# A change to a kernel

A Trainium2 kernel in Tile for eight cores. Each change is traced through the code before it is run; then its result is given, and at the end why.

## The inputs

From the reference program:

~~~python
kernel_name = 'mk_prb_d1_jaxref_r4_0970cb'
_drawn_inputs = setup_float32
def setup_float32(seed: int=0):
    np.random.seed(seed)
    _w = jnp.asarray
    def _L0_attn_setup():
        import jax, jax.numpy as jnp
        import numpy as np
        B, L, D = (2, 512, 256)
        H, HD = (16, 64)
        LD = 64
        key = jax.random.key(0)
        ks = jax.random.split(key, 6)
        s = lambda fan_in: 1.0 / np.sqrt(fan_in)
        x_bld = jax.random.normal(ks[0], (B, L, D), dtype=jnp.float32)
        Wq = jax.random.normal(ks[1], (D, H, HD), dtype=jnp.float32) * s(D)
        Wkv_down = jax.random.normal(ks[2], (D, LD), dtype=jnp.float32) * s(D)
        Wk_up = jax.random.normal(ks[3], (LD, H, HD), dtype=jnp.float32) * s(LD)
        Wv_up = jax.random.normal(ks[4], (LD, H, HD), dtype=jnp.float32) * s(LD)
        Wout = jax.random.normal(ks[5], (H, HD, D), dtype=jnp.float32) * s(H * HD)
        return {'x_bld': x_bld, 'Wq': Wq, 'Wkv_down': Wkv_down, 'Wk_up': Wk_up, 'Wv_up': Wv_up, 'Wout': Wout}
    _L0_attn_in = _L0_attn_setup()
    def _L0_ffn_setup():
        import jax, jax.numpy as jnp
        import numpy as np
        D_MODEL = 256
        key = jax.random.key(0)
        k_x, k_w, k_a1, k_a2 = jax.random.split(key, 4)
        x = jax.random.normal(k_x, (4, 512, D_MODEL), dtype=jnp.float32)
        weight = jax.random.normal(k_w, (D_MODEL, D_MODEL), dtype=jnp.float32) * 0.02
        aux_weight1 = jax.random.normal(k_a1, (D_MODEL, D_MODEL), dtype=jnp.float32) * 0.02
        aux_weight2 = jax.random.normal(k_a2, (D_MODEL, D_MODEL), dtype=jnp.float32) * 0.02
        bias = jnp.zeros((D_MODEL,), dtype=jnp.float32)
        return {'x': x, 'weight': weight, 'aux_weight1': aux_weight1, 'aux_weight2': aux_weight2, 'bias': bias}
    _L0_ffn_in = _L0_ffn_setup()
    _d = {'L0_attn_x_bld': _L0_attn_in['x_bld'], 'L0_attn_Wq': _L0_attn_in['Wq'], 'L0_attn_Wkv_down': _L0_attn_in['Wkv_down'], 'L0_attn_Wk_up': _L0_attn_in['Wk_up'], 'L0_attn_Wv_up': _L0_attn_in['Wv_up'], 'L0_attn_Wout': _L0_attn_in['Wout'], 'L0_ffn_weight': _L0_ffn_in['weight'], 'L0_ffn_aux_weight1': _L0_ffn_in['aux_weight1'], 'L0_ffn_aux_weight2': _L0_ffn_in['aux_weight2'], 'L0_ffn_bias': _L0_ffn_in['bias']}
    _x0 = _d['L0_attn_x_bld']
    _d['L0_attn_x_bld'] = jax.random.normal(jax.random.fold_in(jax.random.key(0), 1), (8, 1024, 256), dtype=_x0.dtype)
    del _x0
    return _d
def setup_float32(seed=0):
    import zlib
    import numpy as np
    out = dict(_drawn_inputs(seed))
    spreads = {'L0_ffn_bias': (0.0, 0.1)}
    factors = {}
    for name, (base, spread) in spreads.items():
        noise = np.random.default_rng([zlib.crc32(name.encode()), seed]).standard_normal(out[name].shape)
        drawn = base * np.exp(spread * noise) if base else spread * noise
        out[name] = jnp.asarray(drawn.astype(out[name].dtype))
    for name, factor in factors.items():
        out[name] = (out[name] * factor).astype(out[name].dtype)
    return out
def setup_inputs():
    return {k: jnp.asarray(v).astype(jnp.bfloat16) for k, v in setup_float32(0).items()}
~~~

## The kernel

This version passes the check below.

~~~python
from contextlib import ExitStack
import concourse.tile as tile
from concourse import bass, mybir
from concourse.libnrt import PhysicalAddress
from concourse.replica_groups import get_dma_mask_from_physical, logical_to_physical_core_id
BF = mybir.dt.bfloat16
F32 = mybir.dt.float32
ACT = mybir.ActivationFunctionType
ALU = mybir.AluOpType
ET = mybir.EngineType
AX = mybir.AxisListType
NC = 4
ORDER = (3, 2, 1, 0)
LAST = ORDER[-1]
R_LO, R_HI = 1e-30, 1e18
WIDE = (3, 2)
def input_shard_spec():
    return {"L0_attn_x_bld": (("core_a", "core_b", "hbm"), None, None)}
def kernel(tc, ins, outs):
    nc = tc.nc
    x = ins["L0_attn_x_bld"]
    out = outs[0]
    msgs = [[2 * c, 2 * c + 1] for c in ORDER[:-1]] + [[2 * LAST], [2 * LAST + 1]]
    with tc.sbuf_pool(name="const", bufs=1) as cp:
        recv = [cp.tile([128, 8, 256 * len(m) + (8 if m is msgs[-1] else 0)], BF, name=f"recv{i}")
                for i, m in enumerate(msgs)]
        recvx = cp.tile([128, 8, 2048], BF, name="recvx")
        flags = recv[NC][:, :, 256:264]
        nc.gpsimd.memset(flags, 1.0)
        with (
            tc.sbuf_pool(name="pp", bufs=9) as pp,
            tc.psum_pool(name="ps", bufs=1) as sps,
            tc.psum_pool(name="po", bufs=1) as ops,
            tc.psum_pool(name="pm", bufs=1) as mps,
            tc.collective(replica_groups=[list(range(8))], shared_outs=[r[:] for r in recv] + [recvx[:]],
                          sems=NC + 2) as cc,
            tc.manual_schedule(engines={ET.PE, ET.Activation, ET.DVE, ET.Pool}),
        ):
            t = body(tc, nc, cc, ins, x, out, recv, recvx, cp, pp, sps, ops, mps)
        guard(tc, nc, cp, out, recv[NC], recvx, t)
def guard(tc, nc, cp, out, last, recvx, t):
    lim = cp.tile([128, 4], F32, name="lim")
    bad = cp.tile([128, 1], F32, name="bad")
    one = cp.tile([128, 1], F32, name="one")
    cnt = cp.tile([1, 1], mybir.dt.int32, name="cnt")
    f = last[:, :, 256:264]
    nc.vector.memset(one[:], 1.0)
    nc.vector.tensor_reduce(out=lim[:, 0:1], in_=f[:, :, 0:4], axis=AX.XY, op=ALU.min)
    nc.vector.tensor_reduce(out=lim[:, 1:2], in_=f[:, :, 4:8], axis=AX.XY, op=ALU.max)
    nc.vector.tensor_scalar(out=lim[:, 2:3], in0=lim[:, 0:1], scalar1=R_LO, scalar2=None, op0=ALU.is_ge)
    nc.vector.scalar_tensor_tensor(out=bad[:], in0=lim[:, 1:2], scalar=R_HI, in1=lim[:, 2:3], op0=ALU.is_le, op1=ALU.mult)
    with tc.psum_pool(name="pg", bufs=1) as gps:
        pc = gps.tile([1, 1], F32, name="pc")
        nc.tensor.matmul(pc[:], lhsT=bad[:], rhs=one[:], start=True, stop=True)
        nc.vector.tensor_copy(out=cnt[:], in_=pc[:])
    good = nc.values_load(cnt[0:1, 0:1], skip_runtime_bounds_check_because="only compared, never an address")
    with tc.If(good < 128):
        exact(tc, nc, out, recvx, t)
def exact(tc, nc, out, recvx, t):
    with (
        tc.sbuf_pool(name="fb", bufs=1) as fp,
        tc.psum_pool(name="fs", bufs=1) as fs,
        tc.psum_pool(name="fm", bufs=1) as fm,
    ):
        ident, wqk, wvo, wd_sb, wf, bias_sb = t["ident"], t["wqk"], t["wvo"], t["wd_sb"], t["wf"], t["bias_sb"]
        nc.vector.tensor_copy(out=recvx[:, 0, :], in_=t["x_sb"][:].rearrange("p a b -> p (a b)"))
        xw = fp.tile([128, 1, 2048], BF, name="xw")
        xn = fp.tile([128, 256], BF, name="fxn")
        xnT, latT, lat_aug, xf = t["xnT"], t["latT"], t["lat_aug"], t["xf"]
        st = fp.tile([128, 6], F32, name="fst")
        mv = fp.tile([128, 2], F32, name="fmv")
        rs = fp.tile([128, 1], F32, name="frs")
        yacc = fp.tile([128, 8, 256], F32, name="yacc")
        wj = fp.tile([128, 2, 1, 128], BF, name="wj")
        wvj = fp.tile([128, 1, 256], BF, name="wvj")
        qj = fp.tile([128, 1024], BF, name="qj")
        ss = fp.tile([128, 1024], F32, name="ss")
        nm = fp.tile([128, 1], F32, name="nm")
        p = fp.tile([128, 1024], BF, name="fp")
        pT = fp.tile([128, 128], BF, name="fpT")
        r = fp.tile([128, 1], F32, name="fr")
        on = fp.tile([128, 128], BF, name="fon")
        oT = fp.tile([128, 128], BF, name="foT")
        hb = fp.tile([128, 256], F32, name="fhb")
        ob = fp.tile([128, 8, 256], BF, name="ob")
        with tc.For_i(0, 8, 1) as b:
            nc.vector.tensor_copy(out=xw[:], in_=recvx[:, bass.ds(b, 1), :])
            for i in range(8):
                xt = xw[:, 0, i * 256:(i + 1) * 256]
                nc.vector.bn_stats(out=st[:], in_=xt)
                nc.vector.bn_aggr(out=mv[:], in_=st[:])
                nc.gpsimd.tensor_scalar_add(rs[:], mv[:, 1:2], 1e-5)
                nc.gpsimd.tensor_tensor(out=rs[:], in0=rs[:], in1=t["nhalf"][:, 0:1], op=ALU.pow)
                nc.vector.tensor_scalar(out=xn[:], in0=xt, scalar1=mv[:, 0:1], scalar2=rs[:], op0=ALU.subtract,
                                        op1=ALU.mult)
                tok = slice(i * 128, (i + 1) * 128)
                for c in range(2):
                    pt = fm.tile([128, 128], BF, name="t")
                    nc.tensor.transpose(pt[:], xn[:, c * 128:(c + 1) * 128], ident[:])
                    nc.vector.tensor_copy(out=xnT[:, c, tok], in_=pt[:])
                pl = fm.tile([128, 256], F32, name="m")
                for c in range(2):
                    nc.tensor.matmul(pl[:, 0:128], lhsT=wd_sb[:, c].rearrange("p a l -> p (a l)"), rhs=xnT[:, c, tok],
                                     start=(c == 0), stop=(c == 1))
                nc.vector.tensor_copy(out=latT[:, tok], in_=pl[:, 0:128])
                pl = fm.tile([128, 256], F32, name="m")
                for c in range(2):
                    nc.tensor.matmul(pl[:, 0:64], lhsT=xnT[:, c, tok], rhs=wd_sb[:, c, 0, :], start=(c == 0), stop=(c == 1))
                nc.vector.tensor_copy(out=lat_aug[:, i, 0:64], in_=pl[:, 0:64])
                pl = fm.tile([128, 256], F32, name="m")
                for c in range(2):
                    nc.tensor.matmul(pl[:], lhsT=xnT[:, c, tok], rhs=wf[:, c, :], start=(c == 0), stop=(c == 1))
                nc.vector.tensor_add(hb[:], pl[:], bias_sb[:])
                nc.scalar.activation(out=hb[:], in_=hb[:], func=ACT.Tanh)
                nc.vector.tensor_add(yacc[:, i, :], hb[:], xt)
            with tc.For_i(0, 8, 1) as j:
                nc.vector.tensor_copy(out=wj[:], in_=wqk[:, :, bass.ds(j, 1), :])
                nc.vector.tensor_copy(out=wvj[:], in_=wvo[:, bass.ds(j, 1), :])
                for i in range(4):
                    pl = fm.tile([128, 256], F32, name="m")
                    for c in range(2):
                        nc.tensor.matmul(pl[:], lhsT=wj[:, c, 0, :], rhs=xnT[:, c, i * 256:(i + 1) * 256],
                                         start=(c == 0), stop=(c == 1))
                    nc.vector.tensor_copy(out=qj[:, i * 256:(i + 1) * 256], in_=pl[:])
                for qt in range(8):
                    nk = (qt + 1) * 128
                    for s in range(2):
                        h = slice(s * 64, s * 64 + 64)
                        sp = fs.tile([128, 1024], F32, name="sp")
                        for k0 in range(0, nk, 512):
                            k1 = min(nk, k0 + 512)
                            nc.tensor.matmul(sp[:, k0:k1], lhsT=qj[h, qt * 128:(qt + 1) * 128], rhs=latT[h, k0:k1],
                                             start=True, stop=True)
                        nc.scalar.activation(out=ss[:, 0:nk], in_=sp[:, 0:nk], func=ACT.Copy, scale=0.125)
                        nc.gpsimd.affine_select(out=ss[:, nk - 128:nk], in_=ss[:, nk - 128:nk], pattern=[[-1, 128]],
                                                compare_op=ALU.is_ge, fill=-3.0e38, base=0, channel_multiplier=1)
                        nc.vector.tensor_reduce(out=nm[:], in_=ss[:, 0:nk], axis=AX.X, op=ALU.max, negate=True)
                        nc.scalar.activation(out=p[:, 0:nk], in_=ss[:, 0:nk], func=ACT.Exp, bias=nm[:])
                        po = fm.tile([128, 65], F32, name="o")
                        for kb in range(qt + 1):
                            pt = fm.tile([128, 128], BF, name="t")
                            nc.tensor.transpose(pt[:], p[:, kb * 128:(kb + 1) * 128], ident[:])
                            nc.vector.tensor_copy(out=pT[:], in_=pt[:])
                            nc.tensor.matmul(po[:], lhsT=pT[:], rhs=lat_aug[:, kb, :], start=(kb == 0), stop=(kb == qt))
                        nc.vector.reciprocal(out=r[:], in_=po[:, 64:65])
                        nc.vector.tensor_scalar_mul(on[:, h], po[:, 0:64], r[:])
                    pt = fm.tile([128, 128], BF, name="t")
                    nc.tensor.transpose(pt[:], on[:], ident[:])
                    nc.vector.tensor_copy(out=oT[:], in_=pt[:])
                    pl = fm.tile([128, 256], F32, name="m")
                    nc.tensor.matmul(pl[:], lhsT=oT[:], rhs=wvj[:, 0, :], start=True, stop=True)
                    nc.vector.tensor_add(yacc[:, qt, :], pl[:], yacc[:, qt, :])
            nc.vector.tensor_copy(out=ob[:], in_=yacc[:])
            nc.sync.dma_start(out=out[bass.ds(b, 1)].rearrange("b (t p) d -> p (b t) d", p=128), in_=ob[:])
def body(tc, nc, cc, ins, x, out, recv, recvx, cp, pp, sps, ops, mps):
    warm = cp.tile([128, 512], BF, name="warm")
    nc.vector.memset(warm[:], 0.0)
    x_sb = cp.tile([128, 8, 256], BF, name="x_sb")
    xr = x[0].rearrange("(t p) d -> p t d", p=128)
    kw_sb = cp.tile([64, 1024], BF, name="kw_sb")
    wv_sb = cp.tile([64, 1024], BF, name="wv_sb")
    wq_sb = cp.tile([128, 2, 1024], BF, name="wq_sb")
    wqr = ins["L0_attn_Wq"].rearrange("(c p) h k -> p c (h k)", p=128)
    wd_sb = cp.tile([128, 2, 2, 64], BF, name="wd_sb")
    wdr = ins["L0_attn_Wkv_down"].rearrange("(c p) l -> p c l", p=128)
    wo_sb = cp.tile([128, 8, 256], BF, name="wo_sb")
    w1_sb = cp.tile([128, 2, 256], BF, name="w1_sb")
    w2_sb = cp.tile([128, 2, 256], BF, name="w2_sb")
    w3_sb = cp.tile([128, 2, 256], BF, name="w3_sb")
    bias_sb = cp.tile([128, 256], BF, name="bias_sb")
    ident = cp.tile([128, 128], BF, name="ident")
    def ld_x(i, eng):
        eng.dma_start(out=x_sb[:, 2 * i:2 * i + 2, :], in_=xr[:, 2 * i:2 * i + 2, :])
    ld_x(3, nc.sync)
    nc.scalar.dma_start(out=kw_sb[:], in_=ins["L0_attn_Wk_up"].rearrange("c h k -> c (h k)"))
    ld_x(0, nc.sync)
    nc.scalar.dma_start(out=wq_sb[:, :, 0:512], in_=wqr[:, :, 0:512])
    ld_x(1, nc.sync)
    nc.scalar.dma_start(out=wd_sb[:, :, 0, :], in_=wdr)
    ld_x(2, nc.sync)
    nc.sync.dma_start(out=wq_sb[:, :, 512:1024], in_=wqr[:, :, 512:1024])
    nc.sync.dma_start(out=wv_sb[:], in_=ins["L0_attn_Wv_up"].rearrange("c h k -> c (h k)"))
    nc.sync.dma_start(out=wo_sb[:], in_=ins["L0_attn_Wout"].rearrange("(j s) k o -> (s k) j o", s=2))
    nc.sync.dma_start(out=w1_sb[:], in_=ins["L0_ffn_weight"].rearrange("(c p) o -> p c o", p=128))
    nc.sync.dma_start(out=w2_sb[:], in_=ins["L0_ffn_aux_weight1"].rearrange("(c p) o -> p c o", p=128))
    nc.sync.dma_start(out=w3_sb[:], in_=ins["L0_ffn_aux_weight2"].rearrange("(c p) o -> p c o", p=128))
    nc.sync.dma_start(out=bias_sb[:], in_=ins["L0_ffn_bias"][None, :].to_broadcast([128, 256]))
    nhalf = cp.tile([128, 2], F32, name="nhalf")
    nc.gpsimd.memset(nhalf[:], -0.5)
    nc.gpsimd.memset(ident[:], 1.0)
    nc.gpsimd.affine_select(out=ident[:], in_=ident[:], pattern=[[-1, 128]], compare_op=ALU.is_equal,
                            fill=0.0, base=0, channel_multiplier=1)
    wkbd = cp.tile([128, 8, 128], BF, name="wkbd")
    wvbd = cp.tile([128, 8, 128], BF, name="wvbd")
    nc.vector.memset(wkbd[:], 0.0)
    nc.vector.memset(wvbd[:], 0.0)
    lat_aug = cp.tile([128, 8, 65], BF, name="lat_aug")
    nc.vector.memset(lat_aug[:, :, 64:65], 1.0)
    flip = [0]
    def stage(shape, dt):
        flip[0] += 1
        n = ("m", "s0", "o", "s1", "s2")[flip[0] % 5]
        return {"m": mps, "o": ops, "s2": s2ps}.get(n, sps).tile(shape, dt, name=n)
    bank = ["m"]
    def misc(shape, dt):
        return {"m": mps, "o": ops}.get(bank[0], late_pool[0]).tile(shape, dt, name=bank[0])
    late_pool = [None]
    wide = ExitStack()
    s2ps = wide.enter_context(tc.psum_pool(name="ps2", bufs=1))
    narrow = ExitStack()
    def split_slot():
        wide.close()
        late_pool[0] = narrow.enter_context(tc.psum_pool(name="pl", bufs=1))
    st = cp.tile([128, 8, 6], F32, name="st")
    mv = cp.tile([128, 8, 2], F32, name="mv")
    rstd = cp.tile([128, 8, 1], F32, name="rstd")
    xn = cp.tile([128, 8, 256], BF, name="xn")
    xnT = cp.tile([128, 2, 1024], BF, name="xnT")
    def ln_stats(i):
        for t in (2 * i, 2 * i + 1):
            nc.vector.bn_stats(out=st[:, t, :], in_=x_sb[:, t, :])
            nc.vector.bn_aggr(out=mv[:, t, :], in_=st[:, t, :])
        t2 = slice(2 * i, 2 * i + 2)
        nc.gpsimd.tensor_scalar_add(rstd[:, t2, :], mv[:, t2, 1:2], 1e-5)
        nc.gpsimd.tensor_tensor(out=rstd[:, t2, :], in0=rstd[:, t2, :], in1=nhalf[:, :, None], op=ALU.pow)
    def ln_norm(i, eng):
        for t in (2 * i, 2 * i + 1):
            eng.tensor_scalar(out=xn[:, t, :], in0=x_sb[:, t, :], scalar1=mv[:, t, 0:1],
                              scalar2=rstd[:, t, :], op0=ALU.subtract, op1=ALU.mult)
    def evac(eng, out_, in_):
        if eng == "A":
            nc.scalar.copy(out=out_, in_=in_)
        else:
            nc.vector.tensor_copy(out=out_, in_=in_)
    def xn_t(i, alloc, eng):
        pt = alloc([128, 2, 2, 128], BF)
        for c in range(2):
            for k in range(2):
                nc.tensor.transpose(pt[:, c, k, :], xn[:, 2 * i + k, c * 128:(c + 1) * 128], ident[:])
        evac(eng, xnT[:, :, i * 256:(i + 1) * 256], pt[:].rearrange("p c k q -> p c (k q)"))
    wqT = cp.tile([128, 8, 2, 128], BF, name="wqT")
    wqk = cp.tile([128, 2, 8, 128], BF, name="wqk")
    wvo = cp.tile([128, 8, 256], BF, name="wvo")
    w12T = cp.tile([128, 2, 256], BF, name="w12T")
    w1T = cp.tile([128, 2, 256], BF, name="w1T")
    wf = cp.tile([128, 2, 256], BF, name="wf")
    xf = cp.tile([128, 8, 256], F32, name="xf")
    def kv_t(dst, src, alloc, engs):
        pt = alloc([128, 8, 64], BF)
        for j in range(8):
            nc.tensor.transpose(pt[:, j, :], src[:, j * 128:(j + 1) * 128], ident[0:64, 0:64])
        for a in range(2):
            for s in range(2):
                h = slice(s * 64, s * 64 + 64)
                evac(engs[a], dst[h, 4 * a:4 * a + 4, h], pt[h, 4 * a:4 * a + 4, :])
    def wq_t(jj, alloc, eng):
        pt = alloc([128, 2, 2, 128], BF)
        for k in range(2):
            for c in range(2):
                nc.tensor.transpose(pt[:, k, c, :], wq_sb[:, c, (2 * jj + k) * 128:(2 * jj + k + 1) * 128], ident[:])
        evac(eng, wqT[:, 2 * jj:2 * jj + 2].rearrange("p a b c -> p (a b c)"), pt[:].rearrange("p a b c -> p (a b c)"))
    def wqk_mm(half, c, alloc, eng):
        pw = alloc([128, 4, 128], F32)
        for i in range(4):
            j = 4 * half + i
            nc.tensor.matmul(pw[:, i, :], lhsT=wqT[:, j, c, :], rhs=wkbd[:, j, :], start=True, stop=True)
        evac(eng, wqk[:, c, 4 * half:4 * half + 4, :], pw[:])
    latT = cp.tile([128, 1024], BF, name="latT")
    def lat(i, alloc, engs):
        pl = alloc([128, 384], F32)
        q = slice(i * 256, i * 256 + 256)
        for c in range(2):
            nc.tensor.matmul(pl[:, 0:256], lhsT=wd_sb[:, c, :, :].rearrange("p a l -> p (a l)"),
                             rhs=xnT[:, c, q], start=(c == 0), stop=(c == 1))
        for k in range(2):
            t = 2 * i + k
            for c in range(2):
                nc.tensor.matmul(pl[:, 256 + 64 * k:320 + 64 * k], lhsT=xnT[:, c, t * 128:(t + 1) * 128],
                                 rhs=wd_sb[:, c, 0, :], start=(c == 0), stop=(c == 1))
        evac(engs[0], latT[:, q], pl[:, 0:256])
        evac(engs[1], lat_aug[:, 2 * i:2 * i + 2, 0:64], pl[:, 256:384].rearrange("p (a b) -> p a b", a=2))
    def wvo_mm(i, eng="D"):
        pw = misc([128, 2, 256], F32)
        for k in range(2):
            nc.tensor.matmul(pw[:, k, :], lhsT=wvbd[:, 2 * i + k, :], rhs=wo_sb[:, 2 * i + k, :], start=True, stop=True)
        evac(eng, wvo[:, 2 * i:2 * i + 2], pw[:])
    def w1_t():
        pt = misc([128, 2, 2, 128], BF)
        for c in range(2):
            for k in range(2):
                nc.tensor.transpose(pt[:, k, c, :], w1_sb[:, c, k * 128:(k + 1) * 128], ident[:])
        nc.vector.tensor_copy(out=w1T[:].rearrange("p a b -> p (a b)"), in_=pt[:].rearrange("p a b c -> p (a b c)"))
    def wf_mm(dst, lh, rh):
        pw = misc([128, 2, 256], F32)
        for m in range(2):
            for c in range(2):
                nc.tensor.matmul(pw[:, m, :], lhsT=lh[:, c, m * 128:(m + 1) * 128], rhs=rh[:, c, :],
                                 start=(c == 0), stop=(c == 1))
        nc.vector.tensor_copy(out=dst[:], in_=pw[:])
    hbs = {}
    def ffn_a(i):
        pf = misc([128, 2, 256], F32)
        for k in range(2):
            for c in range(2):
                t = 2 * i + k
                nc.tensor.matmul(pf[:, k, :], lhsT=xnT[:, c, t * 128:(t + 1) * 128], rhs=wf[:, c, :],
                                 start=(c == 0), stop=(c == 1))
        hbs[i] = cp.tile([128, 2, 256], F32, name=f"hb{i}")
        nc.vector.tensor_add(hbs[i][:], pf[:], bias_sb[:, None, :].to_broadcast([128, 2, 256]))
    def ffn_b(i):
        nc.scalar.activation(out=hbs[i][:], in_=hbs[i][:], func=ACT.Tanh)
        nc.gpsimd.tensor_add(xf[:, 2 * i:2 * i + 2, :], hbs[i][:], x_sb[:, 2 * i:2 * i + 2, :])
    qT = cp.tile([128, NC, 8, 256], BF, name="qT")
    def qproj(c, j, eng="D", alloc=misc):
        pq = alloc([128, 2, 256], F32)
        for i in range(2):
            for k in range(2):
                nc.tensor.matmul(pq[:, i, :], lhsT=wqk[:, k, j + i, :], rhs=xnT[:, k, c * 256:(c + 1) * 256],
                                 start=(k == 0), stop=(k == 1))
        evac(eng, qT[:, c, j:j + 2, :], pq[:])
    rall = cp.tile([128, NC, 8, 2, 2], F32, name="rall")
    outt = cp.tile([128, NC, 2, 256], BF, name="outt")
    on2 = [cp.tile([128, 2, 8, 128], BF, name=f"on{i}") for i in range(2)]
    oT2 = [cp.tile([128, 8, 256], BF, name=f"oT{i}") for i in range(2)]
    ons = {c: on2[ORDER.index(c) % 2] for c in range(NC)}
    oTs = {c: oT2[ORDER.index(c) % 2] for c in range(NC)}
    outl = cp.tile([128, 264], BF, name="outl")
    lims = outl[:, 256:264]
    def y_half(c, qb):
        py = misc([128, 256], F32)
        for j in range(8):
            nc.tensor.matmul(py[:], lhsT=oTs[c][:, j, qb * 128:(qb + 1) * 128], rhs=wvo[:, j, :],
                             start=(j == 0), stop=(j == 7))
        nc.vector.tensor_add(outt[:, c, qb], py[:], xf[:, 2 * c + qb, :])
    def send(ci, c, tt):
        lo, hi = tt[0] - 2 * c, tt[-1] - 2 * c + 1
        for arm in tc.SwitchCoreId([ET.Pool, ET.SP], n=128):
            me = arm.logical % 8
            base = arm.logical - me
            dst = logical_to_physical_core_id(base, arm.node_id_4)
            dpa = PhysicalAddress.from_phys(dst, node_id=arm.node_id_4)
            if me == 0:
                orr = out.rearrange("b (t p) d -> p b t d", p=128)
                nc.sync.dma_start(out=orr[:, 0, tt[0]:tt[-1] + 1, :],
                                  in_=outl[:, None, 0:256] if ci == NC else outt[:, c, lo:hi])
            else:
                mask = get_dma_mask_from_physical(arm.pa.phys, dst)
                src = outl[:] if ci == NC else outt[:, c, lo:hi].rearrange("p a b -> p (a b)")
                cc.remote_dma(recv[ci][:, me], src, remote_sem=cc.sems[ci],
                              pid=dpa.pnc, routing_id=dpa.rid, dma_engine_mask=mask)
    def receive(ci, tt, engs):
        for arm in tc.SwitchCoreId([ET.Pool, ET.SP, ET.Activation], n=128):
            me = arm.logical % 8
            base = arm.logical - me
            dst = logical_to_physical_core_id(base, arm.node_id_4)
            if me == 0:
                cc.wait_entry_barrier(synchronizes=[recv[ci][:]])
                inc = 0
                for r in range(1, 8):
                    p = logical_to_physical_core_id(base + r, arm.node_id_4)
                    inc += bin(get_dma_mask_from_physical(p, dst)).count("1")
                cc.wait_inc(cc.sems[ci], inc, acquire=[recv[ci][:]])
                orr = out.rearrange("b (t p) d -> p b t d", p=128)
                for i, t in enumerate(tt):
                    engs[i].dma_start(out=orr[:, 1:8, t, :], in_=recv[ci][:, 1:8, i * 256:(i + 1) * 256])
                if ci == NC:
                    nc.gpsimd.tensor_copy(out=recv[NC][:, 0, 256:264], in_=outl[:, 256:264])
    def send_x():
        for arm in tc.SwitchCoreId([ET.Pool], n=128):
            me = arm.logical % 8
            base = arm.logical - me
            dst = logical_to_physical_core_id(base, arm.node_id_4)
            dpa = PhysicalAddress.from_phys(dst, node_id=arm.node_id_4)
            if me != 0:
                mask = get_dma_mask_from_physical(arm.pa.phys, dst)
                cc.remote_dma(recvx[:, me], x_sb[:].rearrange("p a b -> p (a b)"), remote_sem=cc.sems[NC + 1],
                              pid=dpa.pnc, routing_id=dpa.rid, dma_engine_mask=mask)
    def receive_x():
        for arm in tc.SwitchCoreId([ET.Pool], n=128):
            me = arm.logical % 8
            base = arm.logical - me
            dst = logical_to_physical_core_id(base, arm.node_id_4)
            if me == 0:
                cc.wait_entry_barrier(synchronizes=[recvx[:]])
                inc = 0
                for r in range(1, 8):
                    p = logical_to_physical_core_id(base + r, arm.node_id_4)
                    inc += bin(get_dma_mask_from_physical(p, dst)).count("1")
                cc.wait_inc(cc.sems[NC + 1], inc, acquire=[recvx[:]])
    def s_part(c, j, g, n):
        sp = (s2ps if n == 2 else sps).tile([128, 2, 512], F32, name=f"s{n}")
        pt = pp.tile([128, 2, 512], BF, name="pt")
        if g < c:
            blocks = [(2 * g, 0, 0), (2 * g + 1, 256, 0)]
            w = 512
        else:
            blocks = [(2 * c, 0, 0), (2 * c + 1, 256, 128)]
            w = 384
        for kb, col, q0 in blocks:
            for s in range(2):
                h = slice(s * 64, s * 64 + 64)
                nc.tensor.matmul(sp[:, s, col:col + 256 - q0], lhsT=latT[h, kb * 128:(kb + 1) * 128],
                                 rhs=qT[h, c, j, q0:256], start=True, stop=True)
        nc.scalar.activation(out=pt[:, :, 0:w], in_=sp[:, :, 0:w], func=ACT.Exp, scale=0.125)
        if g == c:
            v = pt[:].rearrange("p s (b q) -> p s b q", b=2)[:, :, :, 0:128]
            nc.gpsimd.affine_select(out=v, in_=v, pattern=[[0, 2], [0, 2], [1, 128]], compare_op=ALU.is_ge,
                                    fill=0.0, base=0, channel_multiplier=-1)
        return pt, blocks
    pos = {}
    seen = {}
    def pv_part(c, j, pt, blocks):
        first = (c, j) not in pos
        if first:
            pos[c, j] = misc([128, 2, 2, 65], F32)
            seen[c, j] = 0
        po = pos[c, j]
        for kb, col, q0 in blocks:
            for qb in range(q0 // 128, 2):
                for s in range(2):
                    o = col + qb * 128 - q0
                    nc.tensor.matmul(po[:, qb, s, :], lhsT=pt[:, s, o:o + 128], rhs=lat_aug[:, kb, :],
                                     start=first, stop=True, skip_group_check=True)
                    first = False
        seen[c, j] += 1
        if seen[c, j] == c + 1:
            nc.vector.reciprocal(out=rall[:, c, j], in_=po[:, :, :, 64])
            nc.vector.tensor_mul(ons[c][:, :, j, :].rearrange("p b (s k) -> p b s k", s=2), po[:, :, :, 0:64],
                                 rall[:, c, j][:, :, :, None].to_broadcast([128, 2, 2, 64]))
            return True
        return False
    def tr(c, j, n=2):
        pt = misc([128, n, 256], BF)
        for i in range(n):
            for qb in range(2):
                nc.tensor.transpose(pt[:, i, qb * 128:(qb + 1) * 128], ons[c][:, qb, j + i, :], ident[:])
        nc.vector.tensor_copy(out=oTs[c][:, j:j + n, :], in_=pt[:, :, :])
    ws = s2ps.tile([128, 2, 512], F32, name="s2")
    for _ in range(6):
        nc.tensor.matmul(ws[:, 0, :], lhsT=warm[:, 0:128], rhs=warm[:], start=True, stop=True)
    def dummy(n):
        pd = mps.tile([128, 256], F32, name="m")
        for _ in range(n):
            nc.tensor.matmul(pd[:], lhsT=warm[:, 0:128], rhs=warm[:, 0:256], start=True, stop=True)
    ln_stats(3)
    kv_t(wkbd, kw_sb, stage, "AA")
    wq_t(0, stage, "A")
    wq_t(1, stage, "A")
    ln_stats(0)
    nc.gpsimd.tensor_copy(out=wd_sb[:, :, 1, :], in_=wd_sb[:, :, 0, :])
    ln_norm(3, nc.vector)
    xn_t(3, stage, "A")
    ln_stats(1)
    wqk_mm(0, 0, stage, "A")
    wqk_mm(0, 1, stage, "A")
    ln_norm(0, nc.vector)
    xn_t(0, stage, "A")
    ln_stats(2)
    lat(3, stage, "DD")
    qproj(3, 0, "A", stage)
    ln_norm(1, nc.vector)
    lat(0, stage, "DD")
    xn_t(1, stage, "A")
    ln_norm(2, nc.vector)
    ylast = []
    def y_last(j):
        if not ylast:
            ylast.append(late_pool[0].tile([128, 2, 256], F32, name="p"))
        for qb in range(2):
            nc.tensor.matmul(ylast[0][:, qb, :], lhsT=oTs[LAST][:, j, qb * 128:(qb + 1) * 128], rhs=wvo[:, j, :],
                             start=(j == 0 and qb == 0), stop=(j == 7), skip_group_check=True)
    G = []
    for c in ORDER:
        for j in range(8):
            G += [(c, j, g) for g in [c] + list(range(c))]
    B = [G[i:i + 2] for i in range(0, len(G), 2)]
    nb = len(B)
    start = {c: min(b for b in range(nb) if any(g[0] == c for g in B[b])) for c in ORDER}
    X2PE, PE2X, SW, COL = 0.16, 0.20, 0.217, 0.000513
    T = {"pe": 9.2, "A": 9.2, "D": 9.8, "Pool": 9.2}
    rdy = {("q", ORDER[0], 0): 9.2, ("q", ORDER[0], 1): 9.2, ("lat", 3): 9.2, ("lat", 0): 9.8, "xn1": 9.8, "xn3": 9.0,
           "xn0": 9.0, "wq0": 9.0, "wo": 10.0, "w1": 10.5}
    free = {"o": 9.2, "m": 9.2, 0: 9.2, 1: 9.2, 2: 9.2}
    fillers = []
    phase = [0]
    def F(name, cols, f, deps, evs, outs):
        fillers.append(dict(name=name, cost=cols * COL, f=f, deps=deps, evs=evs, outs=outs, ph=phase[0]))
    def L(f, *a):
        return lambda: f(*a)
    def q_fill(c, j):
        F(f"q{c}{j}", 1024, L(qproj, c, j), [f"xn{c}", "wqk%d" % (j // 4)] if j >= 4 else [f"xn{c}"], [("D", 0.6)],
          [("q", c, j), ("q", c, j + 1)])
    def lat_fill(i):
        F(f"lat{i}", 768, L(lat, i, misc, "DD"), [f"xn{i}"], [("D", 0.331), ("D", 0.2)], [("lat", i)])
    c1, c2, c3 = (start[c] for c in ORDER[1:])
    lat_fill(1)
    F("xn2", 512, L(xn_t, 2, misc, "D"), [], [("D", 0.331)], ["xn2"])
    lat_fill(2)
    F("wqt2", 512, L(wq_t, 2, misc, "D"), [], [("D", 0.331)], ["wqt2"])
    q_fill(ORDER[0], 2)
    F("wqt3", 512, L(wq_t, 3, misc, "D"), [], [("D", 0.331)], ["wqt3"])
    F("wqk10", 512, L(wqk_mm, 1, 0, misc, "D"), ["wqt2", "wqt3"], [("D", 0.598)], ["wqk10"])
    F("wqk11", 512, L(wqk_mm, 1, 1, misc, "D"), ["wqt2", "wqt3"], [("D", 0.598)], ["wqk1"])
    q_fill(ORDER[0], 4)
    q_fill(ORDER[0], 6)
    F("kvt", 1000, L(kv_t, wvbd, wv_sb, misc, "DD"), ["wo"], [("D", 0.8)], ["wvbd"])
    F("w1t", 512, L(w1_t), ["w1"], [("D", 0.331)], ["w1T"])
    F("wvo0", 512, L(wvo_mm, 0), ["wvbd"], [("D", 0.598)], ["wvo0"])
    F("w12", 1024, L(wf_mm, w12T, w2_sb, w1T), ["w1T"], [("D", 0.598)], ["w12"])
    F("wvo1", 512, L(wvo_mm, 1), ["wvbd"], [("D", 0.598)], ["wvo1"])
    F("wf", 1024, L(wf_mm, wf, w12T, w3_sb), ["w12"], [("D", 0.598)], ["wf"])
    for j in (0, 2, 4, 6):
        q_fill(ORDER[1], j)
    def ffn_fill(i):
        F(f"ffn{i}", 1024, L(ffn_a, i), ["wf", f"xn{i}"], [("D", 0.598)], [("hb", i)])
    def y_fill(c, qb):
        F(f"y{c}{qb}", 2048, L(y_half, c, qb), ["wvo", ("xf", c)] + [("oT", c, j) for j in range(8)],
          [("D", 0.335)], [("y", c, qb)])
    phase[0] = 1
    F("wvo2", 512, L(wvo_mm, 2), ["wvbd"], [("D", 0.598)], ["wvo2"])
    F("wvo3", 512, L(wvo_mm, 3), ["wvbd"], [("D", 0.598)], ["wvo"])
    ffn_fill(ORDER[0])
    q_fill(ORDER[2], 0)
    y_fill(ORDER[0], 0)
    q_fill(ORDER[2], 2)
    y_fill(ORDER[0], 1)
    q_fill(ORDER[2], 4)
    q_fill(ORDER[2], 6)
    ffn_fill(ORDER[1])
    ffn_fill(ORDER[2])
    phase[0] = 2
    q_fill(ORDER[3], 0)
    y_fill(ORDER[1], 0)
    q_fill(ORDER[3], 2)
    y_fill(ORDER[1], 1)
    q_fill(ORDER[3], 4)
    ffn_fill(ORDER[3])
    q_fill(ORDER[3], 6)
    phase[0] = 3
    y_fill(ORDER[2], 0)
    y_fill(ORDER[2], 1)
    phases = [(1, c1 - 1, [f for f in fillers if f["ph"] == 0]), (c1, c2 - 2, [f for f in fillers if f["ph"] == 1]),
              (c2, c3 - 1, [f for f in fillers if f["ph"] == 2]), (c3, nb - 2, [f for f in fillers if f["ph"] == 3])]
    for b0, b1, fs in phases:
        tot, acc = sum(f["cost"] for f in fs), 0.0
        for f in fs:
            acc += f["cost"]
            f["dl"] = b0 + (b1 - b0) * acc / tot
    def run_evs(pe_end, evs, outs):
        t = pe_end
        for e, us in evs:
            T[e] = max(T[e], pe_end + PE2X) + us
            t = max(t, T[e])
        for o in outs:
            rdy[o] = t
        return t
    pvq, nextS = [], 0
    trq, yq = [], []
    hbq = list(ORDER)
    sendq = [(k, ORDER[k]) for k in range(NC - 1)]
    recvq = []
    left, nrm = {}, {}
    sent_x = []
    def housekeeping():
        if hbq:
            i = hbq[0]
            if ("hb", i) in rdy and rdy["hb", i] + 0.3 <= T["A"]:
                hbq.pop(0)
                ffn_b(i)
                T["A"] += 0.52
                T["Pool"] = max(T["Pool"], T["A"] + 0.18) + 1.1
                rdy["xf", i] = T["Pool"]
        if sendq:
            k, c = sendq[0]
            if all(("y", c, qb) in rdy and rdy["y", c, qb] + 0.3 <= T["pe"] for qb in range(2)):
                sendq.pop(0)
                send(k, c, (2 * c, 2 * c + 1))
                recvq.append((T["pe"] + 4.5, k, c))
        if nextS >= 8 and not sent_x:
            sent_x.append(1)
            send_x()
        if nextS >= start[ORDER[2]] and len(sent_x) == 1:
            sent_x.append(1)
            receive_x()
        if recvq and recvq[0][0] <= T["pe"]:
            _, k, c = recvq.pop(0)
            receive(k, (2 * c, 2 * c + 1), (nc.sync, nc.sync))
    while nextS < nb or pvq or trq or yq or fillers:
        housekeeping()
        pe = T["pe"]
        cand = []
        if nextS < nb and len(pvq) < 7:
            gs = B[nextS]
            need = [("q", g[0], g[1]) for g in gs] + [("lat", g[2]) for g in gs]
            slots = [0, 1, 2] if gs[0][0] in WIDE else [0, 1]
            slots = sorted(slots, key=lambda n: free[n])[:len(gs)]
            if all(n in rdy for n in need):
                st = max([pe] + [rdy[n] + X2PE for n in need] + [free[slots[0]] + X2PE, free[slots[-1]] + X2PE - 0.37])
                cand.append((st - 0.35, 0, st, "S", slots))
        if "p" not in free and nextS < nb and B[nextS][0][0] not in WIDE:
            split_slot()
            free["p"] = free["q"] = free[2]
        gen = [n for n in "omqp" if n in free and (n != "p" or not (nextS >= nb or B[nextS][0][0] == LAST))]
        bk = min(gen, key=lambda n: free[n])
        bt = free[bk] + X2PE
        if pvq:
            g, pt, blocks, ready = pvq[0]
            st = max(pe, ready + X2PE, bt if g[:2] not in pos else 0)
            cand.append((st - (1.0 if len(pvq) > 3 else 0.3), 1, st, "PV", None))
        if trq and trq[0][0] == LAST:
            c, j = trq[0]
            st = max(pe, rdy["on", c, j] + X2PE, bt)
            cand.append((st - 0.3, 2, st, "T1", None))
        elif len(trq) > 1:
            c, j = trq[0]
            st = max(pe, rdy["on", c, j + 1] + X2PE, bt)
            cand.append((st - 0.1 - 0.3 * (len(trq) - 2), 2, st, "T2", None))
        if yq and "wvo" in rdy:
            st = max(pe, rdy["oT", LAST, yq[0]] + X2PE, free["p"] + X2PE)
            cand.append((st - 0.05, 3, st, "Y", None))
        cur = ORDER.index(B[min(nextS, nb - 1)][0][0])
        for f in fillers:
            if f["ph"] > cur:
                break
            if all(d in rdy for d in f["deps"]):
                st = max([pe, bt] + [rdy[d] + X2PE for d in f["deps"]])
                bonus = 1.5 if f["dl"] <= nextS else 0.0
                cand.append((st - bonus, 4, st, "F", f))
                break
        if not cand:
            raise RuntimeError("scheduler is stuck")
        _, _, st, kind, arg = min(cand, key=lambda z: z[:3])
        if kind == "S":
            t = st + SW / 2
            for g, n in zip(gs, arg):
                pt, blocks = s_part(*g, n)
                diag = g[2] == g[0]
                t = max(t, free[n] + X2PE) + (0.197 if diag else 0.262)
                T["A"] = max(T["A"], t + PE2X) + (0.691 if diag else 0.904)
                free[n] = T["A"]
                ready = T["A"]
                if diag:
                    T["Pool"] = max(T["Pool"], T["A"] + 0.18) + 0.58
                    ready = T["Pool"]
                pvq.append((g, pt, blocks, ready))
            pvq.sort(key=lambda z: (ORDER.index(z[0][0]), z[0][1], z[0][2] == z[0][0]))
            T["pe"] = t + SW / 2
            nextS += 1
        elif kind == "PV":
            g, pt, blocks, ready = pvq.pop(0)
            if g[:2] not in pos:
                bank[0] = bk
                left[g[:2]] = bk
                free[bk] = 1e9
            T["pe"] = st + (0.2 if g[2] == g[0] else 0.266)
            if pv_part(g[0], g[1], pt, blocks):
                t = run_evs(T["pe"], [("D", 0.22), ("D", 0.335)], [("on",) + g[:2]])
                free[left[g[:2]]] = t
                nrm[g[0]] = nrm.get(g[0], 0) + 1
                if nrm[g[0]] == 8:
                    k = ORDER.index(g[0])
                    ra = rall[:, g[0]].rearrange("p a b c -> p (a b c)")
                    nc.vector.tensor_reduce(out=lims[:, k:k + 1], in_=ra, axis=AX.X, op=ALU.min)
                    nc.vector.tensor_reduce(out=lims[:, 4 + k:5 + k], in_=ra, axis=AX.X, op=ALU.max)
                    T["D"] += 0.25
                trq.append(g[:2])
        elif kind == "T1":
            c, j = trq.pop(0)
            T["pe"] = st + 0.132
            bank[0] = bk
            tr(c, j, 1)
            yq.append(j)
            free[bk] = run_evs(T["pe"], [("D", 0.198)], [("oT", c, j)])
        elif kind == "T2":
            c, j = trq.pop(0)
            trq.pop(0)
            T["pe"] = st + 0.264
            bank[0] = bk
            tr(c, j)
            free[bk] = run_evs(T["pe"], [("D", 0.331)], [("oT", c, j), ("oT", c, j + 1)])
        elif kind == "Y":
            y_last(yq.pop(0))
            T["pe"] = st + 0.263
        else:
            fillers.remove(arg)
            bank[0] = bk
            arg["f"]()
            T["pe"] = st + arg["cost"]
            free[bk] = run_evs(T["pe"], arg["evs"], arg["outs"])
    while sendq or recvq or hbq:
        T["pe"] += 1.0
        T["A"] = max(T["A"], T["pe"])
        housekeeping()
    c = LAST
    for qb in range(2):
        nc.vector.tensor_add(outl[:, 0:256] if qb else outt[:, c, 0], ylast[0][:, qb, :], xf[:, 2 * c + qb, :])
        send(NC - 1 + qb, c, (2 * c + qb,))
    receive(NC - 1, (2 * c,), (nc.sync,))
    receive(NC, (2 * c + 1,), (nc.scalar,))
    narrow.close()
    return dict(ident=ident, wqk=wqk, wvo=wvo, wd_sb=wd_sb, wf=wf, bias_sb=bias_sb, x_sb=x_sb, xnT=xnT, latT=latT,
                lat_aug=lat_aug, xf=xf, nhalf=nhalf)
~~~

## The check

Each version is built for the chip and then run in the instruction-level simulator with its race detector on. The run must end, and the outputs must be finite and agree with the reference within bounds. A version can fail by a data race, a semaphore race, a deadlock, NaN or inf, wrong values, a read of memory that it has not written, or a refusal by the build. The simulator fills memory that was never written with NaN and refuses most reads of bytes that still belong to an earlier tile. Tile gives a tile its slot at its first write; tiles of one tag take their slots in the order in which the code first writes them, while other ready work may be reordered; a deadlock over slots is found when the kernel is built. The race detector takes semaphore waits and drains, with what follows from them, as order. Queue order serves between TensorE's matmuls and transposes, except in the row-tile case below; on another engine it does not order a compute instruction's write after an earlier compute instruction's read, whatever the distance. It also counts as data races, when nothing orders them, two engines on one PSUM bank and 32-partition quadrant, reads included; two matmuls from different row tiles of one tiling mode into one bank and quadrant; and two Pool instructions in which different Q7 cores both read or both write the same 16 partitions, the cores being counted from each operand's start partition. A wait on an engine's compute instruction covers its earlier compute instructions. Most reads of SBUF or PSUM bytes last written under another tensor's name are refused, padding included.

## Change 1, to the kernel above

~~~diff
--- before.py
+++ after.py
@@ -12,7 +12,7 @@
 NC = 4
 ORDER = (3, 2, 1, 0)
 LAST = ORDER[-1]
-R_LO, R_HI = 1e-30, 1e18
+R_LO, R_HI = 1e-30, 1.0
 WIDE = (3, 2)
 def input_shard_spec():
     return {"L0_attn_x_bld": (("core_a", "core_b", "hbm"), None, None)}
~~~

### Trace

1. The single hunk changes `R_LO, R_HI = 1e-30, 1e18` to `1e-30, 1.0`. No shape, pool, bank, semaphore or index changes. `R_HI` is read once, as the immediate of `op0=ALU.is_le` on `lim[:, 1:2]` in `guard`.

2. What feeds it? `rall` holds `reciprocal` of `po[:, :, :, 64]`, the sum of unshifted exponentials. The max over each chunk goes to `lims[:, 4 + k:5 + k]`, travels in `outl` to core 0's `recv[NC][:, me, 256:264]`, and core 0's own goes there by `nc.gpsimd.tensor_copy`. Query row 0 sums one term, exp(s/8). With normalised x and weights scaled by fan-in, s/8 has spread near 1 and is negative for about half of the 16 heads in 8 batches. So r exceeds 1.0 on partition 0, `bad` is 0 there, the matmul count is below 128, and core 0 enters `exact`.

3. Do cores 1 to 7 enter too? Their flags stay at `nc.gpsimd.memset(flags, 1.0)`, since remote writes go only to core 0 and the copy sits under `me == 0`. Min 1.0 >= 1e-30 gives 1; 1.0 <= 1.0 gives 1; the count is exactly 128. They skip. This closes by equality: 1.0 is exact in bf16 and fp32. A skipped entry matters, as their `recvx` is never written.

4. Now `exact` on core 0 decides. Are its inputs written? `recvx[:, me]` for 1..7 is written by `send_x`, and `receive_x` sums the mask bits of seven senders and waits with `acquire=[recvx[:]]`. Slot 0 is filled by the DVE copy of `x_sb`, [128, 2048]. `bass.ds(b, 1)` runs 0..7 inside the 8 slots. Each core holds one batch, and its index is its output batch.

5. Layer norm: for i=0, `xt` is columns 0..255; i=7 takes 1792..2047. `rs` is var+1e-5 to the power in `nhalf`, still -0.5; both Pool operations start at partition 0, so every Q7 core keeps its own 16 partitions. `xnT`, `latT` and `lat_aug` are rewritten for 128 tokens each; `wd_sb` has both halves, so `latT` repeats the latent on partitions 64..127. Column 64 of `lat_aug` keeps its ones. `yacc` receives tanh(xn·wf + bias) + x, the same as `xf`.

6. Attention: `wj` is [128,2,1,128] and `wvj` [128,1,256], copied before use. `qj` is filled by i=0..3 across 1024 columns. At qt=0, nk=128: one matmul into `sp`; at qt=4, nk=640: pieces 0:512 and 512:640, separate banks; at qt=7, two full banks. The mask keeps p - q >= 0 on the last 128 columns, which is causal. Then max, negated bias, Exp, transposes, and accumulation with `start=(kb == 0)`. The sum includes the diagonal, so it is at least about 1; masked entries of -3e38 give zero. No NaN source appears.

7. Do row tiles meet in one bank? s=0 uses partitions 0..63 and s=1 uses 64..127, both into tag "sp" with one buffer. The second `sp` must wait for the ACT read of the first, which itself follows the first's matmuls. The Trainium skill's PSUM page makes unsynchronised different row tiles into one bank an error; here the slot release orders them.

8. PSUM inside: `sp` takes two banks, tags t, m and o one each, five of eight, with the earlier pools closed. Each of `ss`, `p` and `qj` is read only over columns written in the same trip. `on` is filled by both s before its transpose.

9. Is the output write ordered? The fast path has already written `out` on core 0 through SP and ACT queues; `exact` rewrites it per b through SP. The skill's DMA page says one queue does not order two DMAs, so a completion wait is needed; Tile tracks writes to `out` and emits that wait. Within the loop, the default back edge drains before `ob` is rewritten. All eight batches, eight tiles each, are covered.

10. Cost: about 64 (b, j) trips of sixteen score blocks, several hundred instructions each, is long but finite, and no core waits on core 0 afterwards.

11. Weighing: the change moves core 0 from the fast result to the recomputed one, which carries a max shift and similar bf16 rounding. The riskiest new access is the dynamic read of `recvx`, closed by `cc.wait_inc(cc.sems[NC + 1], inc, acquire=[recvx[:]])` and the slot 0 copy. The forecast is a slower version with right values.

Verdict before the run: it passes the check (chance of passing: 85 in 100).

### Result

The version passed the check.

## Why change 1 passed

A near version read memory that it had not written, or went out of bounds:

~~~text
concourse.bass_interp.WorkerFailure: Worker process crashed during simulation: 2 (exit code 1), 3 (exit code 1), 4 (exit code 1), 5 (exit code 1), 6 (exit code 1), 7 (exit code 1), 8 (exit code 1)
Worker 2 raised RuntimeError: Attempt to read data for sbuf tensor recvx_102 (id: 11) accessed memory that's uninitialized
(The other workers' errors are in this exception's `raised`, and on stderr.)
~~~

From that version to this one:

~~~diff
--- before.py
+++ after.py
@@ -13,5 +13,5 @@
 ORDER = (3, 2, 1, 0)
 LAST = ORDER[-1]
-R_LO, R_HI = 1e-30, -1.0
+R_LO, R_HI = 1e-30, 1.0
 WIDE = (3, 2)
 def input_shard_spec():
~~~

The place where this could most easily have broken is the branch on cores 2 to 8 as the message numbers its workers, the seven that receive nothing. `guard` runs on every core, and `exact` reads `recvx[:, bass.ds(b, 1), :]` for all eight slots. Only core 0's `recvx` is filled by the other cores' `cc.remote_dma(recvx[:, me], ...)`. A core with another index writes slot 0 alone, inside `exact`.

What keeps those cores out is `nc.gpsimd.memset(flags, 1.0)` together with `op0=ALU.is_le`: their maximum is 1.0, the limit is 1.0, equality passes, `bad` is 1 in 128 partitions, and `good < 128` is false. The rule comes from the code.

The near version has `R_LO, R_HI = 1e-30, -1.0`. There 1.0 <= -1.0 is false, the count is 0, every core enters `exact`, and the message reports workers 2 to 8 failing; worker 2's text names an uninitialized read of `recvx_102`. Worker 1 is absent from the list, which fits core 0 having a filled `recvx`.

On core 0, reciprocals above 1.0 are likely, so `exact` probably ran there and gave right values; the result prints no branch.

On a chip. No chip run of this version is shown, and a pass in the simulator leaves that open.

The trace in hindsight. The forecast was right. Step 3 decided it: the untouched flags equal the new limit exactly, so cores 1 to 7 skip `exact`; the near run supports this. Step 10 holds when its "each" is read as each trip: a trip has sixteen (qt, s) blocks with 72 key-block rounds in all, and at three instructions a round plus the rest it issues about 380. Step 6 gives a wrong reason in "The sum includes the diagonal, so it is at least about 1": the bound comes from subtracting the row maximum, whose own term is exp(0), while the diagonal only ensures that each row has an unmasked entry. Step 2 rests on estimated input statistics, not a printed maximum. Step 9 rests on Tile's ordering of the writes to `out`. The pass leaves no failure there, though whether core 0 took the branch is not printed.

To carry over. When a threshold that guards a fallback moves, evaluate the comparison on each core with the value its flags really hold, including default fills and equality, and check that every core that takes the branch has its buffers written.
